# A change to a kernel

A Trainium2 kernel in raw Bass. Each change is traced through the code before it is run; then its result is given, and at the end why.

## The inputs

From the reference program:

~~~python
kernel_name = 'mk_seq_postln_d2_jaxref_r4_8a5948'
~~~

The reference program's inputs, by name, type and shape:

~~~text
L0_attn_x: float32 [4, 1024, 256]
L0_attn_Wq: float32 [256, 256]
L0_attn_Wk: float32 [256, 256]
L0_attn_Wv: float32 [256, 512]
L0_attn_Wg: float32 [256, 512]
L0_attn_Wgk1: float32 [256, 16]
L0_attn_Wgk2: float32 [16, 256]
L0_attn_bgk2: float32 [256]
L0_attn_Wo: float32 [512, 256]
L0_attn_rms_w: float32 [128]
L0_ffn_ln_gamma: float32 [256]
L0_ffn_ln_beta: float32 [256]
L0_ffn_router_w: float32 [8, 256]
L0_ffn_gate_up_w: float32 [8, 1536, 256]
L0_ffn_down_w: float32 [8, 256, 768]
L0_ffn_shared_gate_up_w: float32 [512, 256]
L0_ffn_shared_down_w: float32 [256, 256]
L1_attn_Wq: float32 [512, 256]
L1_attn_bq: float32 [512]
L1_attn_Wk: float32 [512, 256]
L1_attn_bk: float32 [512]
L1_attn_Wv: float32 [256, 256]
L1_attn_bv: float32 [256]
L1_attn_Wo: float32 [256, 256]
L1_attn_bo: float32 [256]
L1_attn_head_norm_w: float32 [16, 16]
L1_attn_lq1: float32 [16, 16]
L1_attn_lk1: float32 [16, 16]
L1_attn_lq2: float32 [16, 16]
L1_attn_lk2: float32 [16, 16]
L1_ffn_Wr: float32 [256, 8]
L1_ffn_Wi: float32 [8, 256, 256]
L1_ffn_Wo: float32 [8, 256, 256]
~~~

## The kernel

This version passes the check below. Parts that the changes do not touch are left out, as marked.

~~~python
from contextlib import ExitStack
import numpy as np
import concourse.bass as bass
from concourse import mybir
F32 = mybir.dt.float32
BF16 = mybir.dt.bfloat16
F32R = mybir.dt.float32r
I32 = mybir.dt.int32
U32 = mybir.dt.uint32
NT = 71
ALU = mybir.AluOpType
ACT = mybir.ActivationFunctionType
AX = mybir.AxisListType.X
class Op:
    def __init__(self, eng, fn, waits, step=1):
        self.eng, self.fn, self.waits, self.step = eng, fn, waits, step
        self.sem, self.value, self.marked = None, 0, False
def flat(x):
    out = []
    for y in x:
        if isinstance(y, (list, tuple)):
            out += flat(y)
        elif y is not None:
            out.append(y)
    return out
class Queues:
    ENGINES = ("pe", "dve", "act", "pool", "sp")
    def __init__(self, nc, ctx, ndma):
        self.q = {e: [] for e in self.ENGINES}
        self.sem = {e: ctx.enter_context(nc.semaphore(f"done_{e}")) for e in self.ENGINES}
        self.dsem = [ctx.enter_context(nc.semaphore(f"dma{i}")) for i in range(ndma)]
        self.dlast = [None] * ndma
        self.n = 0
        self.isem = [ctx.enter_context(nc.semaphore(f"idma{i}")) for i in range(64)]
        self.ilast = [None] * 64
        self.ni = 0
    def add(self, eng, fn, *waits):
        op = Op(eng, fn, flat(waits))
        op.sem = self.sem[eng]
        for w in op.waits:
            w.marked = True
        self.q[eng].append(op)
        return op
    def dma(self, eng, out, in_, *waits):
        k = self.n % len(self.dsem)
        self.n += 1
        waits = flat(waits) + ([self.dlast[k]] if self.dlast[k] else [])
        op = Op(eng, lambda e: e.dma_start(out, in_), waits, 16)
        op.sem, op.marked = self.dsem[k], True
        op.value = 16 + (self.dlast[k].value if self.dlast[k] else 0)
        for w in waits:
            w.marked = True
        self.dlast[k] = op
        self.q[eng].append(op)
        return op
    def idma(self, out, out_off, in_, in_off, *waits):
        k = self.ni % len(self.isem)
        self.ni += 1
        waits = flat(waits) + ([self.ilast[k]] if self.ilast[k] else [])
        op = Op("pool", lambda e: e.indirect_dma_start(out, out_off, in_, in_off), waits, 16)
        op.sem, op.marked = self.isem[k], True
        op.value = 16 + (self.ilast[k].value if self.ilast[k] else 0)
        for w in waits:
            w.marked = True
        self.ilast[k] = op
        self.q["pool"].append(op)
        return op
    def last(self):
        out = [d for d in self.dlast + self.ilast if d]
        for e in self.ENGINES:
            own = [o for o in self.q[e] if o.step == 1]
            if own:
                out.append(own[-1])
        return out
    def barrier(self):
        end = self.last()
        for e in self.ENGINES:
            self.q[e].append(Op(e, None, [o for o in end]))
        for o in end:
            o.marked = True
# ... lines 81 to 91 left out
            def body(e, ops=ops):
                seen = {}
                for o in ops:
                    for w in o.waits:
                        k = id(w.sem)
                        if seen.get(k, 0) < w.value:
                            e.wait_ge(w.sem, w.value)
                            seen[k] = w.value
                    if o.fn:
                        ins = o.fn(e)
                        if o.marked and o.step:
                            ins.then_inc(o.sem, o.step)
            heads[name](body)
def program(nc, A, out, stages=9, dbg=None):
    with ExitStack() as ctx:
        def sb(name, shape, dt=F32, c=ctx):
            return c.enter_context(nc.sbuf_tensor(name, shape, dt))
        Q = Queues(nc, ctx, 40)
        PS = ctx.enter_context(nc.psum_tensor("PS", [128, 8, 512], F32))
        def pe(fn, *w): return Q.add("pe", fn, *w)
        def dve(fn, *w): return Q.add("dve", fn, *w)
        def act(fn, *w): return Q.add("act", fn, *w)
        def pool(fn, *w): return Q.add("pool", fn, *w)
        def mm(o, l, r, start=True, stop=True, w=(), skip=False):
            return pe(lambda e: e.matmul(o, l, r, start=start, stop=stop, skip_group_check=skip), *w)
        def tr(o, i, w=()):
            n = i.shape[0]
            return pe(lambda e: e.transpose(o, i, IDN[0:n, 0:n]), *w)
        def load(name, dst, src, *w, eng="sp"):
            return Q.dma(eng, dst, src, *w)
        def split(hi, lo, src, e1, e2, *w):
            a = e1(lambda e: e.activation(hi, src, ACT.Copy) if e1 is act else e.tensor_copy(hi, src), *w)
            return [a, e2(lambda e: e.tensor_tensor(lo, src, hi.bitcast(F32), ALU.subtract), a, *w)]
        def mm3(o, lh, ll, rh, rl, start, stop, w=()):
            mm(o, lh, rh, start, False, w)
            mm(o, lh, rl, False, False)
            return mm(o, ll, rh, False, stop)
        banks = [(k, []) for k in range(8)]
        def take():
            return banks.pop(0)
        def give(k, *ops):
            banks.append((k, flat(ops)))
        IDN = sb("IDN", [128, 128])
        EPS = sb("EPS", [128, 4])
        ST = sb("ST", [128, 4, 6])
        MV = sb("MV", [128, 4, 2])
        LV = sb("LV", [128, 4])
        RS = sb("RS", [128, 4])
        IREV = sb("IREV", [128, 8])
        GT = [sb(f"GT{i}", [128, 32]) for i in range(2)]
        PI = [sb(f"PI{i}", [128, 32], U32) for i in range(2)]
        XS_D = nc.dram_tensor("xs_sorted", (128 * NT, 256), F32, kind="Internal").ap()
        YS_D = nc.dram_tensor("ys_sorted", (128 * NT, 256), F32, kind="Internal").ap()
        XR_D = nc.dram_tensor("x_resid", (128, 32, 256), F32, kind="Internal").ap()
        l_eps = Q.dma("sp", EPS[:], A["c_eps"])
        l_idn = Q.dma("sp", IDN[:], A["c_idn"])
        l_irev = Q.dma("sp", IREV[:], A["c_irev"])
        def rsqrt(dst, src, tmp, scale, epscol, *w):
            a = act(lambda e: e.activation(tmp, src, ACT.Ln, bias=EPS[:, epscol:epscol + 1], scale=scale), l_eps, *w)
            return act(lambda e: e.activation(dst, tmp, ACT.Exp, scale=-0.5), a)
        def explog():
            act(lambda e: e.preload_act_table_set("natural_log_exp_and_others")).step = 0
        ln_state = {"free": []}
        def ln_stats(tiles, *w):
            ops = []
            for i, t in enumerate(tiles):
                a = dve(lambda e, i=i, t=t: e.bn_stats(ST[:, i, :], t), *w, ln_state["free"])
                ops.append(a)
            for i in range(len(tiles)):
                a = dve(lambda e, i=i: e.bn_aggr(MV[:, i, :], ST[:, i, :]), ops[i])
            return a
        def ln_rstd(n, a):
            return rsqrt(RS[:, 0:n], MV[:, 0:n, 1], LV[:, 0:n], 1.0, 0, a)
        def ln_apply(tiles, outs, r, *w):
            res = []
            for i, (t, o) in enumerate(zip(tiles, outs)):
                res.append(dve(lambda e, i=i, t=t, o=o: e.tensor_scalar(
                    o, t, MV[:, i, 0:1], RS[:, i:i + 1], ALU.subtract, ALU.mult), r, *w))
            ln_state["free"] = [res[-1]]
            return res
        def layernorm(tiles, outs, *w):
            return ln_apply(tiles, outs, ln_rstd(len(tiles), ln_stats(tiles, *w)), *w)
        cA = ExitStack()
        NALL = sb("NALL", [128, 32, 256], F32, cA)
        LGA = sb("LGA", [128, 32, 8], F32, cA)
# ... lines 177 to 180 left out
        with ExitStack() as c1:
            s1 = lambda n, s, d=F32: sb(n, s, d, c1)
            WQ, WK = s1("WQ", [128, 2, 256]), s1("WK", [128, 2, 256])
            WV, WG = s1("WV", [128, 2, 512]), s1("WG", [128, 2, 512])
            W1 = s1("W1", [128, 2, 16])
            W2 = s1("W2", [128, 256])
            WO = s1("WO", [128, 4, 256])
            RMS = s1("RMS", [128, 512])
            GAM, BET = s1("GAM", [128, 256]), s1("BET", [128, 256])
            SGU, SDN = s1("SGU", [128, 2, 512]), s1("SDN", [128, 2, 256])
            RW = s1("RW", [128, 2, 8])
            TRI = s1("TRI", [128, 128])
            MSK = s1("MSK", [128, 128], I32)
            XTS = [s1(f"XTS{i}", [128, 2, 4, 128]) for i in range(2)]
            XS = [s1(f"XS{i}", [128, 4, 256]) for i in range(2)]
            NTT = s1("NTT", [128, 2, 4, 128])
            XG = s1("XG", [128, 512])
            GA, GE, GG = s1("GA", [128, 1024]), s1("GE", [128, 1024]), s1("GG", [128, 1024])
            EP, EM = s1("EP", [128, 2, 512]), s1("EM", [128, 2, 512])
            QG = s1("QG", [128, 2, 2, 512])
            KD, KG = s1("KD", [128, 2, 512]), s1("KG", [128, 2, 512])
            KZ = s1("KZ", [128, 2, 4, 256])
            V = s1("V", [128, 4, 512])
            AT = s1("AT", [128, 16, 128])
            SG = s1("SG", [128, 4, 512])
            Y = s1("Y", [128, 4, 512])
            YT = s1("YT", [128, 16, 128])
            S = s1("S", [128, 2, 2, 4, 128])
            SQ = s1("SQ", [128, 128])
            HS = s1("HS", [128, 2, 512])
            SU = s1("SU", [128, 2, 512])
            SS, SL, SR = s1("SS", [128, 16]), s1("SL", [128, 16]), s1("SR", [128, 16])
            lx, lxs = {}, {}
            def load_xt(t, *w):
                lx[t] = Q.dma("sp", XTS[t % 2][:].rearrange("p k b s -> p (k b) s"), A["xt"][t], *w)
            def load_xs(t, *w):
                lxs[t] = Q.dma("sp", XS[t % 2][:], x_in[:, :, t, :], *w)
# ... lines 218 to 246 left out
            G = {}
# ... lines 248 to 283 left out
            def a1v(t):
                xt = [XTS[t % 2][:, k] for k in range(2)]
                vr = []
                for b in range(4):
                    kb, fr = take()
                    mm(PS[:, kb, :], xt[0][:, b, :], WV[:, 0, :], True, False, [fr, l_v])
                    a = mm(PS[:, kb, :], xt[1][:, b, :], WV[:, 1, :], False, True)
                    a = act(lambda e, kb=kb, b=b: e.activation(V[:, b, :], PS[:, kb, :], ACT.Copy), a, f["v"])
                    give(kb, a)
                    vr.append(a)
                G[t]["vr"] = vr
# ... lines 295 to 482 left out
            def b3(t):
                g_ = G[t]
                ntr = []
                for k in range(2):
                    kb, fr = take()
                    for b in range(4):
                        a = tr(PS[:, kb, 128 * b:128 * b + 128], nav[:, b, t, 128 * k:128 * k + 128], [fr, g_["nr"]])
                    a = dve(lambda e, k=k, kb=kb: e.tensor_copy(NTT[:, k], PS[:, kb, :].rearrange("p (b s) -> p b s", b=4)), a, f["ntt"])
                    give(kb, a)
                    ntr.append(a)
                g_["ntr"] = ntr
# ... lines 494 to 560 left out
        def finish():
            o = Q.dma("sp", out, X[:], Q.last())
            Q.q["sp"].append(Op("sp", None, [o]))
            if dbg is not None:
                dd = Q.dma("sp", dbg, XT[:], Q.last())
                Q.q["sp"].append(Op("sp", None, [dd]))
            Q.emit(nc, ctx)
        if stages < 2:
            return finish()
        def choose(lg, tag, c, *w):
# ... lines 571 to 580 left out
            a = tt(PB[:], PB[:], up(R1[:]), ALU.mult, a)
            def top(m, oh, r, a):
                a = red(m[:], PB[:], ALU.max, a)
                a = tt(T8[:], PB[:], up(m[:]), ALU.is_equal, a)
                a = tt(T8[:], T8[:], IREV[:].unsqueeze(1).to_broadcast(b3), ALU.mult, a, l_irev)
                a = red(r[:], T8[:], ALU.max, a)
                return tt(oh[:], T8[:], up(r[:]), ALU.is_equal, a)
# ... lines 588 to 593 left out
        with ExitStack() as c2:
            s2 = lambda n, s, d=F32: sb(n, s, d, c2)
            WALL = s2("WALL", [128, 8 * 4608])
            SLT, ONE = s2("SLT", [128, 128]), s2("ONE", [128, 128])
            CNT = s2("CNT", [128, 104])
            INC = s2("INC", [128, 32, 8])
            TL, IT, BT_ = (s2(n, [128, 8]) for n in ("TL", "IT", "BT_"))
            TE = s2("TE", [128, 72])
            TI = s2("TI", [128, 72], I32)
            PF = s2("PF", [128, 32])
            XI = [s2(f"XI{i}", [128, 256]) for i in range(3)]
            XIT = [s2(f"XIT{i}", [128, 2, 128]) for i in range(2)]
            SI = s2("SI", [128, 768])
            HI = s2("HI", [128, 768])
            HT = s2("HT", [128, 6, 128])
            t8 = lambda m: m.rearrange("p (t e) -> p t e", e=8)
            CC, TOT = t8(SI[:, 0:256]), t8(SI[:, 256:512])
            C32 = SI[:, 512:768].rearrange("p (e t) -> p e t", t=32)
            CT = t8(HI[:, 0:576])
            POS = t8(HT[:].rearrange("p i s -> p (i s)")[:, 0:256])
            YI = [s2(f"YI{i}", [128, 256]) for i in range(2)]
# ... lines 615 to 642 left out
            for k, oh in enumerate((OH1, OH2)):
                a2 = tt(T8[:], oh[:], POS, ALU.mult, a2)
                a2 = red(PF[:], T8[:], ALU.add, a2)
                a2 = dve(lambda e, k=k: e.tensor_copy(PI[k][:], PF[:]), a2)
                pr_.append(a2)
            a = tt(CT, IT[:].unsqueeze(1).to_broadcast([128, 72, 8]), CNT[:, 32:104].unsqueeze(2).to_broadcast([128, 72, 8]), ALU.is_le, a)
            a = red(TE[:], CT, ALU.add, a)
            a = dve(lambda e: e.tensor_scalar(TE[:], TE[:], 7.0, 4608.0, ALU.min, ALU.mult), a)
            te = dve(lambda e: e.tensor_copy(TI[:], TE[:]), a)
            te.marked = True
            g_ = dve(lambda e: e.tensor_scalar(GT[1][:], R1[:], 1.0, None, ALU.add), g_)
            g_ = dve(lambda e: e.reciprocal(GT[0][:], GT[1][:]), g_)
            g_ = tt(GT[1][:], R1[:], GT[0][:], ALU.mult, g_)
            sc = []
            for t in range(32):
                for k in range(2):
                    sc.append(Q.idma(XS_D, bass.IndirectOffsetOnAxis(PI[k][:, t:t + 1], 0), NALL[:, t, :], None, pr_))
            xf, xtf, yf = [[], [], []], [[], []], [[], []]
            set_free = [[[], [], []], [[], [], []]]
# ... lines 662 to 664 left out
            def load_rows(s):
                lx2[s] = Q.dma("sp", XI[s % 3][:], XS_D[128 * s:128 * s + 128, :], sc, xf[s % 3])
            def turn_rows(s):
                bk = 6 + s % 2
                for k in range(2):
                    a = tr(PS[:, bk, 128 * k:128 * k + 128], XI[s % 3][:, 128 * k:128 * k + 128], [b67[s % 2], lx2[s]])
                xf[s % 3] = [a]
                a = dve(lambda e: e.tensor_copy(XIT[s % 2][:], PS[:, bk, 0:256].rearrange("p (k s) -> p k s", k=2)), a, xtf[s % 2])
                b67[s % 2] = [a]
                xtr2[s] = a
            regs = {}
            def wide(s, off, n):
                return lambda: WALL[:, bass.ds(regs["r"][s % 2] + off, n)]
            def mmr(o, l, get, start, stop, w=()):
                return pe(lambda e: e.matmul(o, l, get(), start=start, stop=stop), *w)
            def expert_of(s):
                def go(e):
                    regs.setdefault("r", {})[s % 2] = e.value_load(TI[0:1, s:s + 1], min_val=0, max_val=7 * 4608)
                    return None
                Q.q["pe"].append(Op("pe", go, [te]))
                Q.q["pe"][-1].step = 0
            def up_piece(s, c):
                bk = 3 * (s % 2) + c
                mmr(PS[:, bk, :], XIT[s % 2][:, 0, :], wide(s, 512 * c, 512), True, False, [set_free[s % 2][c], xtr2[s], l_we])
                return mmr(PS[:, bk, :], XIT[s % 2][:, 1, :], wide(s, 1536 + 512 * c, 512), False, True)
            def hidden(s, a):
                gu = PS[:, 3 * (s % 2):3 * (s % 2) + 3, :].rearrange("p k s -> p (k s)")
                a1_ = act(lambda e: e.activation(SI[:], gu[:, 0:768], ACT.Silu), a, sif)
                a2_ = dve(lambda e: e.tensor_tensor(HI[:], gu[:, 768:1536], SI[:], ALU.mult), a1_, a, hif)
                sif[:] = [a2_]
                for c in range(3):
                    set_free[s % 2][c] = [a2_]
                hr2[s] = a2_
            def turn_hidden(s):
                b0 = 3 * (s % 2)
                for i in range(6):
                    a = tr(PS[:, b0 + i // 4, 128 * (i % 4):128 * (i % 4) + 128], HI[:, 128 * i:128 * i + 128], [set_free[s % 2], hr2[s]])
                hif[:] = [a]
                a = act(lambda e: e.activation(HT[:].rearrange("p i s -> p (i s)"), PS[:, b0:b0 + 2, :].rearrange("p k s -> p (k s)")[:, 0:768], ACT.Copy), a, htf)
                set_free[s % 2][0] = set_free[s % 2][1] = [a]
                ht2[s] = a
            def down(s):
                bk = 3 * (s % 2) + 2
                for i in range(6):
                    a = mmr(PS[:, bk, 0:256], HT[:, i, :], wide(s, 3072 + 256 * i, 256), i == 0, i == 5, [set_free[s % 2][2], ht2[s]])
                htf[:] = [a]
                y = YI[s % 2]
                a = dve(lambda e: e.tensor_copy(y[:], PS[:, bk, 0:256]), a, yf[s % 2])
                set_free[s % 2][2] = [a]
                yf[s % 2] = [Q.dma("sp", YS_D[128 * s:128 * s + 128, :], y[:], a)]
# ... lines 715 to 738 left out
        PARTS = nc.dram_tensor("parts", (2, 3, 512, 4096), BF16, kind="Internal").ap()
        X = sb("X", [128, 32, 256])
        VP_D = nc.dram_tensor("values", (4, 128, 8, 288), F32, kind="Internal").ap()
        with ExitStack() as c3:
            s3 = lambda n, s, d=F32: sb(n, s, d, c3)
            XH, XO = s3("XH", [128, 2, 4096], F32R), s3("XO", [128, 2, 4096], F32R)
            XL = [s3(f"XL{i}", [128, 4, 256]) for i in range(2)]
            YG = [s3(f"YG{i}", [128, 256]) for i in range(12)]
# ... lines 747 to 770 left out
                def turn_x():
                    xr_ = []
                    for k in range(2):
                        kb, fr = take()
                        for i in range(4):
                            a = tr(PS[:, kb, 128 * i:128 * i + 128], xs[i][:, 128 * k:128 * k + 128], [fr, n1])
                        c_ = slice(512 * gI, 512 * gI + 512)
                        h = split(XH[:, k, c_], XO[:, k, c_], PS[:, kb, :], act, dve, a)
                        give(kb, h)
                        xr_ += h
                    xtr[gI] = xr_
                return turn_x
            def gather(t):
                for k in range(2):
                    z = (2 * t + k) % len(YG)
                    gathered.append(Q.idma(YG[z][:], None, YS_D, bass.IndirectOffsetOnAxis(PI[k][:, t:t + 1], 0), ygf[z]))
            gathered, lxl, last_x = [], {}, [None]
            WW = s3("WW", [128, 2, 1024])
            WWH = [s3(f"WWH{i}", [128, 2, 1024], F32R) for i in range(2)]
            WWL = [s3(f"WWL{i}", [128, 2, 1024], F32R) for i in range(2)]
            WV1, BV = s3("WV1", [128, 2, 256]), s3("BV", [128, 256])
            WVH, WVL = s3("WVH", [128, 2, 256], F32R), s3("WVL", [128, 2, 256], F32R)
            VS = s3("VS", [128, 4, 288])
            BB = s3("BB", [128, 2, 2, 4])
            CS = s3("CS", [128, 2, 1024])
            NP = 4
            T1 = [s3(f"TA{i}", [128, 512]) for i in range(NP)]
            T2 = [s3(f"TB{i}", [128, 512]) for i in range(NP)]
            PP = [s3(f"PP{i}", [128, 3, 512], BF16) for i in range(NP)]
            for t in range(6):
                gather(t)
            explog()
            l_v1, l_bv = Q.dma("sp", WV1[:], A["wv1"]), Q.dma("sp", BV[:], A["bv"])
            l_bb, l_cs = Q.dma("sp", BB[:], A["bqk"]), Q.dma("sp", CS[:], A["c_cs"])
            r_ww = []
# ... lines 806 to 811 left out
            def rotate(i, b, qi, fb, hf):
# ... lines 813 to 830 left out
                give(kb, a2)
                r = pool(lambda e: e.tensor_tensor(t1[:], t1[:], t2[:], ALU.add), a1, a2)
                def first():
                    h = act(lambda e: e.activation(pp[:, 0, :], t1[:], ACT.Copy), r, pf[i % NP])
                    return dve(lambda e: e.tensor_tensor(t1[:], t1[:], pp[:, 0, :], ALU.subtract), h)
                def second(d):
                    m = act(lambda e: e.activation(pp[:, 1, :], t1[:], ACT.Copy), d)
                    l = pool(lambda e: e.tensor_tensor(pp[:, 2, :], t1[:], pp[:, 1, :], ALU.subtract), m)
                    tf[i % NP] = [l]
                    w = Q.dma("sp", PARTS[qi, :, 128 * fb:128 * fb + 128, tok:tok + 512].rearrange("c p s -> p c s"), pp[:], l)
                    pf[i % NP] = [w]
                return first, second
            def values(b, q):
                ends = []
                for h in range(2):
# ... lines 846 to 853 left out
                    a = dve(lambda e, h=h, kb=kb: e.tensor_tensor(
                        VS[:, 2 * h:2 * h + 2, 0:272].rearrange("p i (h d) -> p i h d", d=17)[:, :, :, 0:16],
                        PS[:, kb, :].rearrange("p (i h d) -> p i h d", i=2, d=16),
                        BV[:].rearrange("p (h d) -> p h d", d=16).unsqueeze(1).to_broadcast([128, 2, 16, 16]), ALU.add),
                        a, l_bv, vsf)
                    give(kb, a)
                    ends.append(a)
                vsf[:] = [Q.dma("sp", VP_D[b][:, 4 * q:4 * q + 4, :], VS[:], ends)]
            def feeder():
                for gI in range(8):
                    for i in range(4):
                        t = 4 * gI + i
                        if t + 6 < 32:
                            yield lambda t=t, gI=gI, i=i: (combine(gI, i), gather(t + 6))
                        else:
                            yield lambda gI=gI, i=i: combine(gI, i)
                    box = []
                    yield lambda gI=gI, box=box: box.append(combine(gI, 4))
                    yield lambda box=box: box[0]()
# ... lines 873 to 876 left out
            for b in range(4):
                for qi in range(2):
                    for fb in range(4):
                        for hf in range(2):
                            ends.append([rotate(i, b, qi, fb, hf), None])
                            if i > 0:
                                ends[i - 1][1] = ends[i - 1][0][0]()
# ... lines 884 to 891 left out
            for e_ in ends[i - 2:]:
                e_[0][1](e_[1])
            Q.barrier()
        with ExitStack() as c4:
            s4 = lambda n, s, d=F32: sb(n, s, d, c4)
            QS = [s4(f"QS{i}", [128, 4, 1024], BF16) for i in range(4)]
            KS = [s4(f"KS{i}", [128, 4, 1024], BF16) for i in range(4)]
            VP = [s4(f"VP{i}", [128, 8, 288]) for i in range(2)]
            NE_ = 4
            LAG = 2
            NACC = 1
            E = s4("E", [128, NE_, 4, 512])
            IDB = s4("IDB", [128, 128], BF16)
            MR = s4("MR", [128, 128], BF16)
            WO1 = s4("WO1", [128, 2, 256])
            BO, HN = s4("BO", [128, 256]), s4("HN", [128, 256])
            L1, L2, NL = s4("L1", [128, 16]), s4("L2", [128, 16]), s4("NL", [128, 16])
            NM = [s4(f"NM{i}", [128, 4, 8]) for i in range(2)]
            MP = [s4(f"MP{i}", [32, 3, 128], BF16) for i in range(2)]
            MT = s4("MT", [32, 128])
            OT = s4("OT", [128, 1024])
            OA = [s4(f"OA{i}", [128, 8, 256]) for i in range(2)]
            OB = s4("OB", [128, 8, 256])
            RC = s4("RC", [128, 8, 4])
            O1, O2 = s4("O1", [128, 8, 2, 16]), s4("O2", [128, 8, 2, 16])
            MS, ML = s4("MS", [128, 128]), s4("ML", [128, 128])
            LQ = OB[:].rearrange("p i d -> p (i d)").rearrange("p (a d) -> p a d", d=256)
            explog()
            l_m = Q.dma("sp", E[:, 0, 0, 0:128], A["c_mrc"])
            l_idb = act(lambda e: e.activation(IDB[:], IDN[:], ACT.Copy))
            l_mr = act(lambda e: e.activation(MR[:], E[:, 0, 0, 0:128], ACT.Copy), l_m)
            l_o1 = Q.dma("sp", WO1[:], A["wo1"])
            l_bo, l_hn = (Q.dma("sp", d[:], A[n]) for d, n in ((BO, "bo"), (HN, "hn")))
            l_lq = Q.dma("sp", LQ[:, 0:4, :], A["lam"])
            z_k = [(pool if i % 2 else dve)(lambda e, i=i: e.memset(KS[i][96:128], 1.0)) for i in range(4)]
            li = 0.8 - 0.6 * 1.0
            a = dve(lambda e: e.tensor_tensor(LQ[:, 0, :], LQ[:, 0, :], LQ[:, 1, :], ALU.mult), l_lq)
            a2 = dve(lambda e: e.tensor_tensor(LQ[:, 2, :], LQ[:, 2, :], LQ[:, 3, :], ALU.mult), l_lq)
            a = dve(lambda e: e.tensor_reduce(L1[:], LQ[:, 0, :].rearrange("p (h d) -> p h d", d=16), AX, ALU.add), a)
            a2 = dve(lambda e: e.tensor_reduce(L2[:], LQ[:, 2, :].rearrange("p (h d) -> p h d", d=16), AX, ALU.add), a2)
            lq_free = a2
            a = act(lambda e: e.activation(L1[:], L1[:], ACT.Exp), a)
            a = act(lambda e: e.activation(L2[:], L2[:], ACT.Exp), a2)
            nl = dve(lambda e: e.scalar_tensor_tensor(out=NL[:], in0=L2[:], scalar=-li, in1=L1[:], op0=ALU.add, op1=ALU.subtract), a)
            hn = dve(lambda e: e.tensor_scalar(HN[:], HN[:], 1.0 - li, None, ALU.mult), l_hn)
            kvread = {}
            fl, ml, vr = {}, {}, {}
            turn = {"n": 0, "free": [[], []]}
            SB = [4, 5, 6] if NACC == 1 else [4, 5]
            single = {"n": 0, "free": [[] for _ in SB]}
            acc_free = [[], []]
            later = []
            def pair():
                k = turn["n"] % 2
                turn["n"] += 1
                return k, turn["free"][k]
            def pv(k):
                return PS[:, 2 * k:2 * k + 2, :]
            def fetch(v):
                b, g = v // 8, v % 8
                ops = []
                for qi, D in ((0, QS[v % 4]), (1, KS[v % 4])):
                    for r0, n, kp in ((0, 3, 0), (48, 2, 1), (80, 1, 2)):
                        for c in range(n):
                            src = PARTS[qi, c if qi == 0 else kp, 64 * g:64 * g + 64, 1024 * b:1024 * b + 1024]
                            ops.append(Q.dma("sp", D[r0 + 16 * c:r0 + 16 * c + 16, :, :],
                                             src.rearrange("(j r) s -> r j s", r=16), kvread.get(v - 4)))
                fl[v] = ops
# ... lines 960 to 964 left out
            def load_values(b):
                vr[b] = [Q.dma("sp", VP[b % 2][:], VP_D[b], vread.get(b - 2))]
            def maxima(v):
# ... lines 968 to 970 left out
                def step(i, js):
                    k, fr = pair()
                    W = 128 * (i + 1)
                    for n_, j in enumerate(js):
                        lhs = Qs[0:96, j, 128 * i:128 * i + 128]
                        for p in range((W + 511) // 512):
# ... lines 977 to 979 left out
                            if 512 * p + n == W:
                                a = mm(PS[:, bank, n - 128:n], IDB[:], MR[:], False, True, [l_idb, l_mr], skip=True)
                    if len(js) == 2:
                        src, dst = pv(k)[:, :, 0:W], nm[:, js[0]:js[0] + 2, i]
# ... lines 984 to 989 left out
            def subtract_rows(v, a):
# ... lines 991 to 994 left out
                nmfree[v % 2] = [tm]
                h = act(lambda e: e.activation(mp[:, 0, :], p_, ACT.Copy, scale=-1.0), tm, mpfree[v % 2])
                d = dve(lambda e: e.scalar_tensor_tensor(out=MT[:], in0=p_, scalar=-1.0, in1=mp[:, 0, :],
                                                         op0=ALU.mult, op1=ALU.subtract), h, mtfree)
# ... lines 999 to 1004 left out
            def exponentials(v):
# ... lines 1006 to 1008 left out
                for p in range(2):
                    for kt in range(4 * p + 4):
# ... lines 1011 to 1013 left out
                        for pr in range(2):
                            def step(p=p, kt=kt, q0=q0, n=n, pr=pr, st=st):
# ... lines 1016 to 1020 left out
                                for x in range(2):
# ... lines 1022 to 1025 left out
                                    lhs = Ks[0:99, j, 128 * kt:128 * kt + 128]
                                    a = mm(PS[:, bank, 0:n], lhs, Qs[0:99, j, q0:q0 + n], True, True, [fr, fl[v], ml[v], z_k])
                                    a = act(lambda e, j=j, bank=bank: e.activation(E[:, ei, j, 0:n], PS[:, bank, 0:n], ACT.Exp, scale=0.25),
                                            a, efree[ei], l_mr)
                                    single["free"][z] = [a]
                                    st["r"].append(a)
                                if pr == 1:
                                    if q0 == 128 * kt:
                                        st["r"] = [pool(lambda e: e.affine_select(
                                            out=E[:, ei, :, 0:128], in_=E[:, ei, :, 0:128], pattern=[[0, 4], [1, 128]],
                                            compare_op=ALU.is_ge, fill=0.0, base=0, channel_multiplier=-1), st["r"])]
# ... lines 1037 to 1040 left out
                        def av(ei, reads, p=p, kt=kt, q0=q0, n=n):
# ... lines 1042 to 1046 left out
                            if kt == 4 * p + 3:
# ... lines 1048 to 1052 left out
                                if p == 1:
                                    kvread[v] = [a]
                                    if g == 7:
                                        vread[b] = [a]
                                    later.append([3, lambda: heads(v)])
                        st["av"] = av
                return steps
            oar = {}
            def heads(v):
                b, g = v // 8, v % 8
# ... lines 1063 to 1071 left out
                a = dve(lambda e: e.tensor_tensor(rc4[:, :, :, 1], rc4[:, :, :, 1],
                        NL[:, h0:h0 + 2].unsqueeze(1).to_broadcast([128, 8, 2]), ALU.mult), a, nl)
                b4 = [128, 8, 2, 16]
                x1 = dve(lambda e: e.tensor_tensor(O1[:], ov[:, :, :, 0, 0:16], rc4[:, :, :, 0].unsqueeze(3).to_broadcast(b4), ALU.mult), a, rcfree)
                x2 = dve(lambda e: e.tensor_tensor(O2[:], ov[:, :, :, 1, 0:16], rc4[:, :, :, 1].unsqueeze(3).to_broadcast(b4), ALU.mult), a, rcfree)
                turn["free"][k] = [x2]
                a = pool(lambda e: e.tensor_tensor(
                    OA[b % 2][:, :, 16 * h0:16 * h0 + 32].rearrange("p i (h d) -> p i h d", d=16), O1[:], O2[:], ALU.add),
                    x1, x2, oread[b % 2])
                rcfree[:] = [a]
                oar.setdefault(b, []).append(a)
                if g == 7:
                    norm(b)
            obfree = [lq_free]
            def norm(b):
                oa = OA[b % 2]
                oh = oa[:].rearrange("p i (h d) -> p (i h) d", d=16)
                sq = pool(lambda e: e.tensor_tensor(OB[:], oa[:], oa[:], ALU.mult), oar[b], obfree)
                bo = pool(lambda e: e.tensor_tensor(X[:, 8 * b:8 * b + 8, :], X[:, 8 * b:8 * b + 8, :],
                          BO[:].unsqueeze(1).to_broadcast([128, 8, 256]), ALU.add), l_bo)
                def means():
                    a = dve(lambda e: e.tensor_reduce(MS[:], OB[:].rearrange("p i (h d) -> p (i h) d", d=16), AX, ALU.add), sq)
                    later.append([2, lambda: roots(a)])
                def roots(ob_read):
                    r = rsqrt(MS[:], MS[:], ML[:], 1.0 / 16, 1, ob_read)
                    a = pool(lambda e: e.tensor_tensor(oh, oh, MS[:].unsqueeze(2).to_broadcast([128, 128, 16]), ALU.mult), r)
                    a = pool(lambda e: e.tensor_tensor(oa[:], oa[:], HN[:].unsqueeze(1).to_broadcast([128, 8, 256]), ALU.mult), a, hn)
                    later.append([9, lambda: project(b, a, bo, ob_read)])
                later.append([4, means])
            def project(b, a, bo, ob_read):
                oa = OA[b % 2]
                OTT = OB[:].rearrange("p i d -> p (i d)").rearrange("p (k s) -> p k s", k=2)
                tt_ = []
                for kk in range(2):
                    k, fr = pair()
                    for i in range(8):
                        a2 = tr(PS[:, 2 * k + i // 4, 128 * (i % 4):128 * (i % 4) + 128], oa[:, i, 128 * kk:128 * kk + 128], [fr, a])
                    a3 = act(lambda e, kk=kk, k=k: e.activation(OTT[:, kk, :], pv(k).rearrange("p k s -> p (k s)"), ACT.Copy), a2, ob_read)
                    turn["free"][k] = [a3]
                    tt_.append(a3)
                oread[b % 2] = [a2]
                def out_product(q):
                    k, fr = pair()
                    for i in range(4):
                        i_ = 4 * q + i
                        o = PS[:, 2 * k + i // 2, 256 * (i % 2):256 * (i % 2) + 256]
                        mm(o, OTT[:, 0, 128 * i_:128 * i_ + 128], WO1[:, 0, :], True, False, [fr, tt_, l_o1])
                        a3 = mm(o, OTT[:, 1, 128 * i_:128 * i_ + 128], WO1[:, 1, :], False, True)
                    t0 = 8 * b + 4 * q
                    a4 = dve(lambda e: e.tensor_tensor(
                        X[:, t0:t0 + 4, :], X[:, t0:t0 + 4, :], pv(k).rearrange("p k (i d) -> p (k i) d", i=2), ALU.add), a3, bo)
                    turn["free"][k] = [a4]
                    obfree[:] = [a3]
                    xs = [X[:, t0 + i, :] for i in range(4)]
                    st = ln_stats(xs, a4)
                    def rstd():
                        r = ln_rstd(4, st)
                        later.append([1, lambda: apply(r)])
                    def apply(r):
                        xdone[2 * b + q] = ln_apply(xs, xs, r)
                        if q == 0:
                            later.append([0, lambda: out_product(1)])
                    later.append([1, rstd])
                later.append([2, lambda: out_product(0)])
            xdone = {}
            def due():
                now = [x for x in later if x[0] <= 0]
                later[:] = [x for x in later if x[0] > 0]
                for x in later:
                    x[0] -= 1
                for x in now:
                    x[1]()
# ... lines 1144 to 1146 left out
            for v in range(-2, 32):
# ... lines 1148 to 1157 left out
                if v + 2 < 32:
                    later.append([2 if v >= 0 else 0, lambda v=v, a=cnt["nm"]: subtract_rows(v + 2, a)])
                if v % 8 == 3 and v // 8 + 1 < 4:
                    load_values(v // 8 + 1)
                if v < 0:
                    due()
            for av_ in cnt["pend"]:
                av_()
            while later:
                due()
            Q.barrier()
        if stages < 4:
            return finish()
        with ExitStack() as c5:
            s5 = lambda n, s, d=F32: sb(n, s, d, c5)
            RW2 = s5("RW2", [128, 2, 8])
            COMB = s5("COMB", [128, 32, 8])
            WI = s5("WI", [128, 8, 2, 256])
            WO2 = s5("WO2", [128, 8, 2, 256])
            CH, CL = s5("CH", [128, 2, 8, 256], F32R), s5("CL", [128, 2, 8, 256], F32R)
            XF = [s5(f"XF{i}", [128, 2, 512]) for i in range(2)]
            ZH, ZL = s5("ZH", [128, 2, 4096], F32R), s5("ZL", [128, 2, 4096], F32R)
            YO = [s5(f"YO{i}", [128, 4, 256]) for i in range(2)]
# ... lines 1181 to 1200 left out
            def logits(n, ev):
                for i in range(4):
                    t = 4 * n + i
                    mm(pl[:, t, :], XF[n % 2][:, 0, 128 * i:128 * i + 128], RW2[:, 0, :], True, False, [frl, l_rw, ev])
                    a = mm(pl[:, t, :], XF[n % 2][:, 1, 128 * i:128 * i + 128], RW2[:, 1, :], False, True)
                xff[n % 2].append(a)
                return a
            def join(e_):
                kb, fr = take()
                for m in range(2):
                    for k in range(2):
                        a = mm(PS[:, kb, 256 * m:256 * m + 256], WI[:, e_, k, 128 * m:128 * m + 128], WO2[:, e_, k, :],
                               k == 0, k == 1, [fr, l_w[e_]])
                c_ = split(CH[:, :, e_, :], CL[:, :, e_, :], PS[:, kb, :].rearrange("p (m o) -> p m o", m=2), act, dve, a)
                give(kb, c_)
                cr.append(c_)
# ... lines 1217 to 1221 left out
            give(kl, lg_read)
            up = lambda m: m.unsqueeze(2).to_broadcast([128, 32, 8])
            a = tt(OH1b[:], OH1b[:], up(M1b[:]), ALU.mult, a)
            a = tt(OH2b[:], OH2b[:], up(M2b[:]), ALU.mult, a)
            rr = tt(COMB[:], OH1b[:], OH2b[:], ALU.add, a)
            stores = []
            for n in range(8):
# ... lines 1229 to 1247 left out
                stores.append(Q.dma("sp", out[:, 4 * n:4 * n + 4, :], y[:], n1))
            Q.q["sp"].append(Op("sp", None, Q.last()))
        Q.emit(nc, ctx)
def layout(inputs):
    f = lambda n: np.ascontiguousarray(np.asarray(inputs[n]))
    kc = lambda w: np.ascontiguousarray(w.reshape(-1, 128, w.shape[-1]).transpose(1, 0, 2))
    bc = lambda v, n=128: np.ascontiguousarray(np.broadcast_to(v.reshape(1, -1), (n, v.size)))
    a = {}
    x = f("L0_attn_x")
    a["x"] = np.ascontiguousarray(x.reshape(32, 128, 256).transpose(1, 0, 2))
    a["xt"] = np.ascontiguousarray(x.reshape(4, 8, 128, 2, 128).transpose(1, 4, 3, 0, 2).reshape(8, 128, 8, 128))
    a["wq0"], a["wk0"], a["wv0"], a["wg0"] = (kc(f("L0_attn_W" + n)) for n in "qkvg")
    a["wgk1"] = kc(f("L0_attn_Wgk1"))
    a["wgk2"] = np.concatenate([f("L0_attn_Wgk2"), f("L0_attn_bgk2").reshape(1, 256), np.zeros((111, 256), np.float32)])
    a["wo0"] = kc(f("L0_attn_Wo"))
    a["rms"] = bc(np.tile(f("L0_attn_rms_w"), 4))
    a["gam"], a["bet"] = bc(f("L0_ffn_ln_gamma")), bc(f("L0_ffn_ln_beta"))
    i = np.arange(128)
    same = (i[:, None] // 64) == (i[None, :] // 64)
    up = same & (i[:, None] <= i[None, :])
    a["c_tri"] = up.astype(np.float32) / 16
    a["c_msk"] = up.astype(np.int32)
    a["c_idn"] = np.eye(128, dtype=np.float32)
    a["c_eps"] = np.tile(np.array([1e-5, 1e-6, 1.0, 0.0], np.float32), (128, 1))
    a["c_irev"] = np.tile(np.arange(8, 0, -1).astype(np.float32), (128, 1))
    tk = lambda w: kc(np.ascontiguousarray(w.T))
    a["rw"] = tk(f("L0_ffn_router_w"))
    a["we"] = np.stack([np.concatenate([tk(g).reshape(128, -1), tk(d).reshape(128, -1)], 1)
                        for g, d in zip(f("L0_ffn_gate_up_w"), f("L0_ffn_down_w"))])
    a["c_slt"] = (i[:, None] < i[None, :]).astype(np.float32)
    a["c_cnt"] = np.tile(np.concatenate([128.0 * np.arange(32), np.arange(72)]).astype(np.float32), (128, 1))
    a["sgu"], a["sdn"] = tk(f("L0_ffn_shared_gate_up_w")), tk(f("L0_ffn_shared_down_w"))
    other = (np.arange(512) // 16) * 16 + (np.arange(512) + 8) % 16
    w, bb = [], []
    for n in "qk":
        W, v = f("L1_attn_W" + n), f("L1_attn_b" + n)
        w.append(tk(np.concatenate([W, W[other]])))
        bb.append(np.stack([v.reshape(4, 128).T, v[other].reshape(4, 128).T], 1))
    a["wqk"] = np.stack(w)
    a["bqk"] = np.ascontiguousarray(np.stack(bb, 1))
    inv = (1.0 / np.float32(10000.0) ** (np.arange(8, dtype=np.float32) / np.float32(8))).astype(np.float32)
    ang = (np.arange(1024, dtype=np.float32)[None, :] * inv[:, None]).astype(np.float32)
    row = np.arange(128) % 16
    sign = np.where(row < 8, -1.0, 1.0).astype(np.float32)[:, None]
    a["c_cs"] = np.ascontiguousarray(np.stack([np.cos(ang)[row % 8], np.sin(ang)[row % 8] * sign], 1).astype(np.float32))
    later = np.where(i[None, :] > i[:, None], -1e30, 0.0).astype(np.float32)
    a["c_mrc"] = later
    a["wv1"], a["wo1"] = tk(f("L1_attn_Wv")), tk(f("L1_attn_Wo"))
    a["bv"], a["bo"], a["hn"] = bc(f("L1_attn_bv")), bc(f("L1_attn_bo")), bc(f("L1_attn_head_norm_w"))
    a["lam"] = np.ascontiguousarray(np.stack([bc(f("L1_attn_" + n)) for n in ("lq1", "lk1", "lq2", "lk2")], 1))
    a["wr2"] = kc(f("L1_ffn_Wr"))
    a["wi"] = np.stack([tk(w) for w in f("L1_ffn_Wi")])
    a["wo2"] = np.stack([kc(w) for w in f("L1_ffn_Wo")])
    return a
def kernel(**inputs):
    import concourse.bacc as bacc
    from concourse.bass_utils import run_bass_kernel_spmd
    a = layout(inputs)
    nc = bacc.Bacc("TRN2", target_bir_lowering=False, num_devices=1)
    aps = {k: nc.dram_tensor("in_" + k, v.shape, mybir.dt.from_np(v.dtype), kind="ExternalInput").ap() for k, v in a.items()}
    out = nc.dram_tensor("out_0_dram", (128, 32, 256), F32, kind="ExternalOutput").ap()
    program(nc, aps, out)
    r = run_bass_kernel_spmd(nc, [{"in_" + k: v for k, v in a.items()}], core_ids=[0])
    got = r.results[0]["out_0_dram"]
    return np.ascontiguousarray(got.transpose(1, 0, 2).reshape(4, 1024, 256))
~~~

## The check

Each version is built for the chip and then run in the instruction-level simulator with its race detector on. The run must end, and the outputs must be finite and agree with the reference within bounds. A version can fail by a data race, a semaphore race, a deadlock, NaN or inf, wrong values, a read of memory that it has not written, or a refusal by the build. The simulator fills memory that was never written with NaN and refuses most reads of bytes that still belong to an earlier tile.

## Change 1, to the kernel above

~~~diff
--- before.py
+++ after.py
@@ -904,7 +904,7 @@
             IDB = s4("IDB", [128, 128], BF16)
             MR = s4("MR", [128, 128], BF16)
             WO1 = s4("WO1", [128, 2, 256])
-            BO, HN = s4("BO", [128, 256]), s4("HN", [128, 256])
+            BO, HN = s4("BO", [128, 256]), s4("HN", [128, 2])
             L1, L2, NL = s4("L1", [128, 16]), s4("L2", [128, 16]), s4("NL", [128, 16])
             NM = [s4(f"NM{i}", [128, 4, 8]) for i in range(2)]
             MP = [s4(f"MP{i}", [32, 3, 128], BF16) for i in range(2)]
@@ -933,7 +933,10 @@
             a = act(lambda e: e.activation(L1[:], L1[:], ACT.Exp), a)
             a = act(lambda e: e.activation(L2[:], L2[:], ACT.Exp), a2)
             nl = dve(lambda e: e.scalar_tensor_tensor(out=NL[:], in0=L2[:], scalar=-li, in1=L1[:], op0=ALU.add, op1=ALU.subtract), a)
-            hn = dve(lambda e: e.tensor_scalar(HN[:], HN[:], 1.0 - li, None, ALU.mult), l_hn)
+            hn = [dve(lambda e, k=k: e.tensor_scalar(WO1[:, k, :], WO1[:, k, :], HN[:, k:k + 1], 1.0 - li, ALU.mult, ALU.mult), l_hn, l_o1)
+                  for k in range(2)]
+            bo = [pool(lambda e, b=b: e.tensor_tensor(X[:, 8 * b:8 * b + 8, :], X[:, 8 * b:8 * b + 8, :],
+                  BO[:].unsqueeze(1).to_broadcast([128, 8, 256]), ALU.add), l_bo, z_k) for b in range(4)]
             kvread = {}
             fl, ml, vr = {}, {}, {}
             turn = {"n": 0, "free": [[], []]}
@@ -1086,18 +1089,23 @@
             def norm(b):
                 oa = OA[b % 2]
                 oh = oa[:].rearrange("p i (h d) -> p (i h) d", d=16)
-                sq = pool(lambda e: e.tensor_tensor(OB[:], oa[:], oa[:], ALU.mult), oar[b], obfree)
-                bo = pool(lambda e: e.tensor_tensor(X[:, 8 * b:8 * b + 8, :], X[:, 8 * b:8 * b + 8, :],
-                          BO[:].unsqueeze(1).to_broadcast([128, 8, 256]), ALU.add), l_bo)
+                sq, ml_ = [], []
+                def square(i):
+                    sq.append(pool(lambda e: e.tensor_tensor(OB[:, i, :], oa[:, i, :], oa[:, i, :], ALU.mult), oar[b], obfree))
                 def means():
                     a = dve(lambda e: e.tensor_reduce(MS[:], OB[:].rearrange("p i (h d) -> p (i h) d", d=16), AX, ALU.add), sq)
-                    later.append([2, lambda: roots(a)])
+                    later.append([1, lambda: roots(a)])
                 def roots(ob_read):
                     r = rsqrt(MS[:], MS[:], ML[:], 1.0 / 16, 1, ob_read)
-                    a = pool(lambda e: e.tensor_tensor(oh, oh, MS[:].unsqueeze(2).to_broadcast([128, 128, 16]), ALU.mult), r)
-                    a = pool(lambda e: e.tensor_tensor(oa[:], oa[:], HN[:].unsqueeze(1).to_broadcast([128, 8, 256]), ALU.mult), a, hn)
-                    later.append([9, lambda: project(b, a, bo, ob_read)])
-                later.append([4, means])
+                    for i in range(8):
+                        later.append([1 + i, lambda i=i: scale(i, r)])
+                    later.append([10, lambda: project(b, ml_, bo[b], ob_read)])
+                def scale(i, r):
+                    ml_.append(pool(lambda e: e.tensor_tensor(oh[:, 16 * i:16 * i + 16, :], oh[:, 16 * i:16 * i + 16, :],
+                                    MS[:, 16 * i:16 * i + 16].unsqueeze(2).to_broadcast([128, 16, 16]), ALU.mult), r))
+                for i in range(8):
+                    later.append([i, lambda i=i: square(i)])
+                later.append([9, means])
             def project(b, a, bo, ob_read):
                 oa = OA[b % 2]
                 OTT = OB[:].rearrange("p i d -> p (i d)").rearrange("p (k s) -> p k s", k=2)
@@ -1115,7 +1123,7 @@
                     for i in range(4):
                         i_ = 4 * q + i
                         o = PS[:, 2 * k + i // 2, 256 * (i % 2):256 * (i % 2) + 256]
-                        mm(o, OTT[:, 0, 128 * i_:128 * i_ + 128], WO1[:, 0, :], True, False, [fr, tt_, l_o1])
+                        mm(o, OTT[:, 0, 128 * i_:128 * i_ + 128], WO1[:, 0, :], True, False, [fr, tt_, hn])
                         a3 = mm(o, OTT[:, 1, 128 * i_:128 * i_ + 128], WO1[:, 1, :], False, True)
                     t0 = 8 * b + 4 * q
                     a4 = dve(lambda e: e.tensor_tensor(
@@ -1293,7 +1301,8 @@
     later = np.where(i[None, :] > i[:, None], -1e30, 0.0).astype(np.float32)
     a["c_mrc"] = later
     a["wv1"], a["wo1"] = tk(f("L1_attn_Wv")), tk(f("L1_attn_Wo"))
-    a["bv"], a["bo"], a["hn"] = bc(f("L1_attn_bv")), bc(f("L1_attn_bo")), bc(f("L1_attn_head_norm_w"))
+    a["bv"], a["bo"] = bc(f("L1_attn_bv")), bc(f("L1_attn_bo"))
+    a["hn"] = np.ascontiguousarray(f("L1_attn_head_norm_w").reshape(2, 128).T)
     a["lam"] = np.ascontiguousarray(np.stack([bc(f("L1_attn_" + n)) for n in ("lq1", "lk1", "lq2", "lk2")], 1))
     a["wr2"] = kc(f("L1_ffn_Wr"))
     a["wi"] = np.stack([tk(w) for w in f("L1_ffn_Wi")])
~~~

### Trace

1. The diff, hunk by hunk.
 - `HN` shrinks from [128, 256] to [128, 2].
 - `hn` becomes two DVE ops that scale `WO1[:, k, :]` in place. `bo` becomes four Pool ops on `X`, issued in the prologue.
 - In `norm`, the square is cut into eight Pool ops on `OB[:, i, :]`, and the MS multiply into eight on `oh`. The HN multiply is gone, and the counts in `later` change.
 - The `out_product` matmul waits on `hn` in place of `l_o1`.
 - `layout` gives `a["hn"]` as (128, 2).
 No semaphore or PSUM bank is added.

2. `HN` shape and meaning. The old `bc` filled a [128, 256] tile, so the vector has 256 values. `reshape(2, 128).T` puts channel 128k+p at row p, column k. The load `Q.dma("sp", d[:], A[n])` then has equal shapes, (128, 2).
 `WO1` comes from `tk(...)`, that is `kc(w.T)`, whose `reshape(-1, 128, ...)` puts input channel 128k+p at [p, k, :]. `OTT[:, kk, :]` holds transposes of `oa[:, i, 128*kk:...]`, so its partition p is channel 128kk+p. Element k=1, p=5 is channel 133 in all three. The factor 1.0-li = 0.8 is applied once, through the second scalar. The old multiply came after the mean of squares, so moving it into the weights gives the same product up to rounding.

3. Is the new `tensor_scalar` legal? It has one SBUF tensor of 256 fp32 per partition, a [128, 1] fp32 pointer scalar and one fp32 immediate, all starting at partition 0. The Trainium skill's section on scalar operands of VectorE allows either form, and its same-dtype rule binds only two pointer scalars. Each output element overwrites only its own input.

4. Who writes `WO1` and `HN` before the read? Both DVE ops wait on `l_hn, l_o1`. The removed wait on `l_o1` at the matmul is therefore carried by `hn`: the first matmul waits on both list entries through `flat`. The second matmul, which reads `WO1[:, 1, :]`, has no wait of its own but sits behind that wait on the PE queue. In the printed lines nothing else reads `WO1`. The moved wait covers the load and the scaling.

5. The early `bo` ops. Could they touch `X` while the combine phase still writes it? `Q.barrier()` closes c3, and it makes each queue wait for the last op of every engine and for the DMA semaphores. `BO` is covered by `l_bo`. The wait `z_k` names Pool and DVE memsets queued earlier, and those carry no wait on Pool's `bo`, so no cycle forms. The slices are 0..7, 8..15, 16..23 and 24..31, with `b=b` bound in each lambda. `a4` for batch b waits on `bo[b]`, handed to `project` as its parameter, before it updates `X[:, t0:t0+4, :]`. With the local assignment gone from `norm`, `bo[b]` resolves to the outer list.

6. The counts in `later`. An entry appended inside `due` at tick T with count n runs at T+n+1, because decrementing happens before the callbacks run. `heads` calls `norm` inside a `due`.
 - square(0) runs at T+1, square(4) at T+5, square(7) at T+8.
 - means, with count 9, runs at T+10 and finds eight entries in `sq`.
 - roots, with count 1, runs at T+12.
 - scale(0) runs at T+14, scale(4) at T+18, scale(7) at T+21.
 - project, with count 10, runs at T+23, with eight entries in `ml_`.
 Neither list is flattened while incomplete. The final `while later: due()` drains the last batch in the same relative order.

7. Slices and closures. `oh` has 128 groups of 16, and group 16i+h is head h of row i. Slice 16i..16i+15 matches `MS[:, 16*i:16*i+16]`; i=7 gives 112..127, the last groups. The broadcast shape [128, 16, 16] equals the slice's shape. `square` and `scale` hold i as a parameter, so lambdas run at emission keep their own value.

8. Hazards on `OA` and `OB`. The squares read `oa` after `oar[b]`, which holds all eight head ops once g == 7. The skill's GPSIMD page warns that successive Pool instructions do not order the cores against each other, but here explicit waits exist. Could scale overwrite `oa` while a square still reads it? Scale waits on `r`, which follows means, which waits on every square. `project` transposes after all of `ml_`, and its ACT copy into `OTT` waits on `ob_read`, the means reduction that itself waited on all writes of `OB`.

9. The next batch. `obfree` is now read at T+1..T+8 instead of T. It still has to hold the previous batch's last `a3`, whose chain is about a dozen ticks behind `project`. Whole batches are eight v apart, each with 24 exponential steps; the lines that call `due` in that loop are left out. A full-batch gap far exceeds about 35 ticks if `due` follows those steps. `MS` reuse by the next means waits on the new squares, which wait on PE products of the old batch, themselves behind `ml_`. `oread[b % 2]` is needed only two batches later. `OA` for b+1 is the other buffer.

10. Normalisation state and PSUM. `project` is issued later, but `pair()` hands out slots and free lists at that moment, and each user stores its reader at once. `out_product(1)` still follows `apply` of q=0, so `ST`, `MV` and `RS` keep their single-chain order. `xdone` is complete before the closing barrier.

11. Weighing. No printed line gives a certain fault. The riskiest new access is `project` reading all of `oa` after eight separately deferred multiplies. It is closed by `later.append([10, ...])` falling after the last `[1 + i, ...]`, so `ml_` is full when waited on. The residual doubt lies in the unseen tick rate between batches. A pass is the forecast.

Verdict before the run: it passes the check (chance of passing: 93 in 100).

### Result

The version passed the check.

## Why change 1 passed

A near version failed with a data race:

~~~text
RaceCondition: Serialization hazard (Pool instruction with Q7 core 0 writing SBUF partitions 96-111 then Pool instruction with Q7 core 6 writing SBUF partitions 96-111): the earlier instruction is Pool instruction #334 and engine Pool is only synchronized with Pool instructions through #332 when the current instruction issues; two Q7 cores both reading, or both writing, the same 16 SBUF partitions at the same time can corrupt data and hang the Pool engine (seen on trn2 hardware). Make the Pool engine wait for the earlier instruction's completion before it issues the current one.
Earlier instruction:
[cut]
~~~

From that version to this one:

~~~diff
--- before.py
+++ after.py
@@ -937,5 +937,5 @@
                   for k in range(2)]
             bo = [pool(lambda e, b=b: e.tensor_tensor(X[:, 8 * b:8 * b + 8, :], X[:, 8 * b:8 * b + 8, :],
-                  BO[:].unsqueeze(1).to_broadcast([128, 8, 256]), ALU.add), l_bo) for b in range(4)]
+                  BO[:].unsqueeze(1).to_broadcast([128, 8, 256]), ALU.add), l_bo, z_k) for b in range(4)]
             kvread = {}
             fl, ml, vr = {}, {}, {}
~~~

The weak spot is the new place of the `bo` adds. `z_k` puts `e.memset(KS[i][96:128], 1.0)` on Pool for i = 1 and 3. Those operands start at partition 96, so Q7 core 0 serves 96-111 and core 1 serves 112-127. The hoisted adds on `X[:, 8 * b:8 * b + 8, :]` start at partition 0, so core 6 serves 96-111. Different bytes do not help. The rule comes from the message: two cores both writing the same 16 partitions at once can corrupt data and hang the Pool engine. The Trainium skill's GPSIMD page adds that consecutive Pool instructions are no barrier between cores.

The near version waits only on `l_bo`. Its message names exactly core 0 and then core 6 on 96-111, with Pool known complete only through #332 while #334 is the earlier instruction. That is likely the i = 3 memset followed by the b = 0 add. The added `z_k` makes Pool wait for its own memsets' completion, and the run passes.

In the old kernel the add stood in `norm` behind `sq`, which waited on `oar[b]`. Those are much later Pool operations, and waiting for their count on Pool's semaphore covers the memsets.

On a chip. No chip run of this version is shown, and a pass in the simulator leaves that open.

The trace in hindsight. The forecast was right, but no step closed the real risk. Step 5 read the deciding wait only as a cycle question ("no cycle forms") and never mapped `KS[i][96:128]` to cores. Step 8 cited the warning about Pool cores but applied it only to `OA` and `OB`. Step 11 is false in "The riskiest new access is `project`": it is the hoisted `bo` add after the Pool memsets, as the near run shows.

Step 9 is false in "about a dozen ticks behind `project`" for the last `a3`: project at T+23, products at T+26 and T+31, so 8 ticks. Its conclusion also rested on the left-out loop that calls `due`; the pass settles that doubt for the simulator. The tick numbers of step 6 recount correctly.

When a Pool instruction is moved next to others, compare the operands' start partitions: if one starts at 96 and the next covers all 128 partitions from 0, different Q7 cores serve the same 16 partitions, and where both write them, or both read them, Pool must wait for the earlier one's completion even when the tensors differ.
